# A change to a kernel

A Trainium2 kernel in raw Bass. Each change is traced through the code before it is run; then its result is given, and at the end why.

## The inputs

From the reference program:

~~~python
kernel_name = 'mk_gnn_preln_d4_gnn_r8_8c3d23'
_drawn_inputs = setup_inputs
~~~

## The kernel

This version passes the check below. Parts that the changes do not touch are left out, as marked.

~~~python
import concourse.bass as bass
from concourse import mybir
from contextlib import ExitStack
class Steps:
    def __init__(self, eng, sem):
        self.eng, self.sem, self.base, self.k = eng, sem, 0, 0
    def at(self, base):
        self.base, self.k = base, 0
    def __call__(self, ins):
# ... lines 10 to 15 stand in the diff
                      L2_gnn_upd_w2, L2_gnn_upd_b2, L2_gnn_ln_gamma, L2_gnn_ln_beta, L3_gnn_W, L3_gnn_a, out):
    f32, i32 = mybir.dt.float32, mybir.dt.int32
    ALU, ACT, AX = mybir.AluOpType, mybir.ActivationFunctionType, mybir.AxisListType
    P = 128
    N, F = x.shape
    E, ED = edge_attr_64.shape
    GD = L2_gnn_global_state.shape[0]
    HEADS, HF = L3_gnn_a.shape[0], F // L3_gnn_a.shape[0]
    U = 7
    NT = U * -(-N // (P * U))
    NI = NT // U
    NFULL, NTAIL = N // P, N % P
    G = 8
    PAIRS = -(-E // (2 * G * P))
    NG, ET = 2 * PAIRS, 2 * PAIRS * G
    EFULL, ETAIL = E // P, E % P
    NW = NT * P + P
# ... lines 33 to 42 stand in the diff
            return ctx.enter_context(nc.sbuf_tensor(name, shape, dt))
        X = sb("X", [P, NT, F])
        acc = sb("acc", [P, 2, NW])
        rcnt = sb("rcnt", [P, NW])
        Hflat = sb("Hbuf", [P, 2 * NT * P])
        Hbuf = Hflat[:, :].rearrange("p (k n) -> p k n", k=2)
        scol = Hflat[:, 0:NW]
        work = sb("work", [P, 8192])
        srcI = sb("srcI", [P, ET], i32)
        dstF = sb("dstF", [P, ET])
        dl = sb("dl", [P, ET])
        base0 = sb("base0", [P, NG])
        baseF = sb("baseF", [P, NG])
        baseI = sb("baseI", [1, NG], i32)
        step = sb("step", [P, 1])
        sweeps = sb("sweeps", [1, 4], i32)
        idx = sb("idx", [P, 2, G], i32)
# ... lines 60 to 63 left out
        ones = sb("ones", [P, P])
        ident = sb("ident", [P, P])
        small = sb("small", [P, 8])
        dwin = sb("dwin", [P, 2, HEADS])
        PS = [ctx.enter_context(nc.psum_tensor(f"ps{i}", [P, 2, 512], f32)) for i in range(4)]
# ... lines 69 to 73 left out
        def W(name):
            return wt[:, W_NAMES.index(name), :]
        iota = W("iota")
# ... lines 77 to 83 left out
        onehot = work[:, 4096:5120].rearrange("p (j f) -> p j f", j=G)
        bufB = work[:, 5120:6144].rearrange("p (j f) -> p j f", j=G)
        bufC = work[:, 6144:7168].rearrange("p (j f) -> p j f", j=G)
        ea = work[:, 7168:8192].rearrange("p (s c) -> p s c", s=2)
        st = work[:, 0:2 * U * F].rearrange("p (a o f) -> p a o f", a=U, o=2)
# ... lines 89 to 96 left out
        def phase():
            s, mine = ExitStack(), []
            uid = phase.n
            phase.n += 1
            def sem(name):
                mine.append(nc.alloc_semaphore(f"{name}_{uid}"))
                return mine[-1]
            s.callback(nc.all_engine_barrier)
            s.callback(lambda: nc.clear_and_free_semaphores(mine))
            return s, sem
        phase.n = 0
        def prepare():
            s, sem = phase()
            with s:
                loaded, indices, filled, pads = sem("loaded"), sem("indices"), sem("filled"), sem("pads")
                steps, asfloat, turned, kept, made = (sem("vector_steps"), sem("asfloat"), sem("turned"), sem("kept"),
                                                      sem("made"))
# ... lines 114 to 132 left out
                with nc.Block() as block:
                    @block.sync
                    def _(sp):
# ... lines 136 to 147 left out
                                             v[EFULL * P:E].rearrange("(o c) -> o c", o=1)).then_inc(indices, 16)
                                n += 1
                        prepare.n_idx = n
# ... lines 151 to 156 stand in the diff
                        if NTAIL:
                            load(X[0:NTAIL, NFULL, :], x[NFULL * P:N, :])
                        load(W("m1n"), L2_gnn_msg_w1[0:F, :])
# ... lines 160 to 173 left out
                        for o in range(2):
                            load(cols[:, B1 + o:B1 + o + 1], L1_gnn_b1[o * P:(o + 1) * P].rearrange("(f o) -> f o", o=1))
                            load(cols[:, B2 + o:B2 + o + 1], L1_gnn_b2[o * P:(o + 1) * P].rearrange("(f o) -> f o", o=1))
                        load(ub1, L2_gnn_upd_b1.rearrange("(f o) -> f o", o=1))
# ... lines 178 to 187 stand in the diff
                    def _(pool):
                        pool.iota(iota, [[1, P]], base=0, channel_multiplier=0,
                                  allow_small_or_imprecise_dtypes=True).then_inc(pads, 1)
                        pool.iota(small[:, 0:1], [[0, 1]], base=0, channel_multiplier=1,
                                  allow_small_or_imprecise_dtypes=True).then_inc(pads, 1)
                    @block.vector
                    def _(dve):
# ... lines 195 to 200 stand in the diff
                        dve.memset(ablk, 0.0)
                        dve.memset(zero4, 0.0)
                        dve.memset(ones[:, :], 1.0)
# ... lines 204 to 256 left out
                    def _(pe):
# ... lines 258 to 275 left out
                        pe.wait_ge(filled, 2)
                        pe.matmul(PS[1][:, 1, 0:NG], ones[0:1, :], base0[0:1, :], start=True, stop=True).then_inc(made, 1)
                        pe.wait_ge(filled, 3)
# ... lines 279 to 284 stand in the diff
            gbuf = {"wide": g256, "attention": g132}.get(kind, g128)
            with s:
                base_ready, idx_ready, used, hot = sem("base_ready"), sem("idx_ready"), sem("groups_used"), sem("onehot_ready")
                gathered = [sem(f"gathered{k}") for k in range(2)]
                side = [sem(f"side_loaded{k}") for k in range(2)]
                gate, steps, added, summed = sem("gate"), sem("vector_steps"), sem("added"), sem("summed")
                turned, copied, hidden, relu_done, start = (sem("turned"), sem("copied"), sem("hidden"), sem("relu_done"),
                                                            sem("start"))
                logit, colmax, topped, spread, shift, weighted, scaled, wide_w, wsteps = (
                    sem("dst_logits"), sem("colmax"), sem("topped"), sem("spread"), sem("shift"), sem("weights_ready"),
                    sem("scaled"), sem("weights_spread"), sem("rescale_ready"))
# ... lines 296 to 304 stand in the diff
                        count = pool.value_load(sweeps[0:1, 0:1], min_val=1, max_val=NT)
                        with pool.Fori(0, count) as sw:
                            with pool.Fori(0, PAIRS) as i:
                                for k in range(2):
                                    n = sw * NG + 2 * i + k
                                    pool.wait_ge(idx_ready, n + 1)
                                    pool.wait_ge(used, n + 1)
                                    pool.sem_inc(gate)
                                    for j in range(G):
                                        pool.indirect_dma_start(
                                            gbuf[:, k, j, :], None, table,
                                            bass.IndirectOffsetOnAxis(ap=idx[:, k, j:j + 1], axis=0)
                                        ).then_inc(gathered[k], 16)
# ... lines 318 to 322 left out
                            def load(n, t, k, tiles, tail):
                                sp.wait_ge(used, n + 1)
                                to = ea[:, k, :].rearrange("p (j c) -> p j c", c=ED)
                                if tiles:
                                    sp.dma_start(to[:, 0:tiles, :], eat[:, bass.ds(t, tiles), :]).then_inc(side[k], 16)
                                else:
                                    sp.sem_inc(side[k], 16)
                                if tail:
                                    sp.dma_start(to[0:ETAIL, tiles, :], edge_attr_64[EFULL * P:E, :]).then_inc(side[k], 16)
                                else:
                                    sp.sem_inc(side[k], 16)
# ... lines 334 to 353 left out
                    def _(act):
                        count = act.value_load(sweeps[0:1, 0:1], min_val=1, max_val=NT)
                        with act.Fori(0, count) as sw:
# ... lines 357 to 366 stand in the diff
                                        act.wait_ge(turned, n + 1)
                                        act.copy(bufB[:, 0:4, :], PS[1][:, 0, :].rearrange("p (j f) -> p j f", j=4)
                                                 ).then_inc(copied, 1)
# ... lines 370 to 386 left out
                    def _(pe):
                        count = pe.value_load(sweeps[0:1, 0:1], min_val=1, max_val=NT)
                        pe.sem_inc(used, 2)
                        with pe.Fori(0, count) as sw:
                            with pe.Fori(0, PAIRS) as i:
                                for k in range(2):
# ... lines 393 to 431 left out
                                    else:
                                        pe.wait_ge(gathered[k], (G * 16) * (m + 1))
                                        lhs = [gbuf[:, k]]
                                    for j in range(G):
                                        if kind == "message" and j % 4 == 0:
# ... lines 437 to 443 stand in the diff
                    @block.vector
                    def _(dve):
                        link = Steps(dve, steps)
# ... lines 447 to 456 left out
                        with dve.Fori(0, count) as sw:
# ... lines 458 to 469 left out
                            with dve.Fori(0, PAIRS) as i:
                                for k in range(2):
# ... lines 472 to 510 left out
                                    dve.wait_ge(used, n + 3)
                                    dve.wait_ge(added, n + 1)
                                    link(dve.tensor_tensor(acc[:, 0:halves, bass.ds(win, P)], acc[:, 0:halves, bass.ds(win, P)],
# ... lines 514 to 526 stand in the diff
                steps, var, root = sem("vector_steps"), sem("var"), sem("root")
                me, mo = stats[:, :, 1], stats[:, :, 4]
                with nc.Block() as block:
                    @block.vector
                    def _(dve):
# ... lines 532 to 543 left out
                        link(dve.scalar_tensor_tensor(out=nb, in0=mean, scalar=-1.0, in1=r, op0=ALU.mult, op1=ALU.mult))
                    @block.scalar
# ... lines 546 to 553 stand in the diff
            with s:
                normed, turned, copied, proj, evac = sem("normed"), sem("turned"), sem("copied"), sem("proj"), sem("evac")
                moved = sem("moved")
                stored = [sem(f"stored{a}") for a in range(U)]
                stored2 = [sem(f"stored_d{a}") for a in range(U)] if kind == "attention" else None
                width = {"plain": F, "message": F, "attention": TW}[kind]
# ... lines 560 to 606 stand in the diff
                                        pe.matmul(to, ones[0:1, :], rows[0:1, 1, :], start=False, stop=True).then_inc(proj, 1)
                                    else:
                                        pe.matmul(PS[2 + a % 2][:, 0, 0:F + 2 * HEADS], hs[:, a, :], wext[:, :],
                                                  start=True, stop=True).then_inc(proj, 1)
# ... lines 611 to 628 stand in the diff
                                of = hn[:, a, :] if kind == "plain" else nm[:, a, 0:width]
                                sp.dma_start(table[bass.ds(t * P, P), :], of).then_inc(stored[a], 16)
                                if kind == "attention":
                                    sp.dma_start(T_DST[bass.ds(t * P, P), :], nm[:, a, TW:TW + HEADS]).then_inc(stored2[a], 16)
                        for a in range(U):
                            sp.wait_ge(stored[a], 16 * NI)
                            if kind == "attention":
                                sp.wait_ge(stored2[a], 16 * NI)
        def nodes(kind):
            s, sem = phase()
            with s:
                meaned, dense, act1, dense2, act2, turned, taken, moved, steps = (
# ... lines 641 to 653 stand in the diff
                    "update": [[("w2u", (acc, 0)), ("u1h", (Hbuf, 0))]],
                }.get(kind)
                bias = {"l0": [B0], "conv1": [B1, B1 + 1], "conv2": [B2, B2 + 1], "update": [CU]}.get(kind)
                with nc.Block() as block:
                    @block.vector
                    def _(dve):
# ... lines 660 to 667 left out
                        if kind == "final":
# ... lines 669 to 673 left out
                            link(dve.tensor_scalar(acc[:, 1, :], acc[:, 1, :], ATT_EPS, None, ALU.add))
                            link(dve.reciprocal(acc[:, 1, :], acc[:, 1, :]))
# ... lines 676 to 687 stand in the diff
                            for a in range(U):
                                t = i * U + a
# ... lines 690 to 695 left out
                                if kind == "conv3":
                                    R = Hbuf[:, 0, bass.ds(t * P, P)]
                                    link(dve.tensor_tensor(tmp[:, a, :], PS[2 + a % 2][:, 0, 0:F], R, ALU.add))
                                    dve.scalar_tensor_tensor(out=Xt, in0=tmp[:, a, :], scalar=0.0, in1=Xt, op0=ALU.max,
                                                             op1=ALU.add).then_inc(taken, 1)
                                    dve.wait_ge(taken, t + 1)
# ... lines 702 to 708 stand in the diff
                                if kind == "update":
                                    Y = Hbuf[:, 1, bass.ds(t * P, P)]
                                    dve.tensor_copy(Y, PS[2 + a % 2][:, 0, 0:F]).then_inc(taken, 1)
# ... lines 712 to 714 left out
                    def _(act):
                        if kind == "final":
# ... lines 717 to 729 stand in the diff
                                    last.then_inc(act1, 1)
                                    if kind == "update":
                                        act.wait_ge(dense2, t + 1)
                                        act.activation(st[:, a, 1, :], PS[a % 2][:, 1, 0:P], ACT.Identity,
                                                       bias=cols[:, UB2:UB2 + 1]).then_inc(act2, 1)
# ... lines 735 to 749 stand in the diff
                                    sp.dma_start(table[bass.ds(t * P, P), :], nm[:, a, 0:width]).then_inc(stored[a], 16)
                            for a in range(U):
                                sp.wait_ge(stored[a], 16 * NI)
# ... lines 753 to 768 stand in the diff
                                        pe.matmul(to[:, 0, 0:F], st[:, a, q, :], W(f"c3l{q}0"), start=q == 0, stop=q == 1)
                                    for q in range(2):
# ... lines 771 to 775 left out
                                else:
                                    last = pe.transpose(to[:, 0, 0:P], st[:, a, int(kind == "update"), :], ident[:, :])
                                last.then_inc(turned, 1)
                            for a in range(U):
# ... lines 780 to 791 stand in the diff
                                    last.then_inc(dense, 1)
                                    if kind == "update":
# ... lines 794 to 800 left out
        def add_update():
            moments()
            s, sem = phase()
            with s:
                loaded, z, steps = sem("loaded"), sem("z"), sem("vector_steps")
                with nc.Block() as block:
                    @block.sync
                    def _(sp):
                        for to, v in ((gamma, L2_gnn_ln_gamma), (beta, L2_gnn_ln_beta)):
# ... lines 810 to 826 stand in the diff
                                Xt = X[:, bass.ds(t, 1), :].rearrange("p o f -> p (o f)")
                                dve.wait_ge(z, t + 1)
                                link(dve.tensor_tensor(tmp[:, a, :], tmp[:, a, :], gamma, ALU.mult))
                                link(dve.tensor_tensor(tmp[:, a, :], tmp[:, a, :], beta, ALU.add))
                                link(dve.tensor_tensor(Xt, Xt, tmp[:, a, :], ALU.add))
                                link(dve.bn_stats(stats[:, bass.ds(t, 1), :].rearrange("p o c -> p (o c)"), Xt))
        def write_out():
            s, sem = phase()
            with s:
                stored = sem("out_stored")
                with nc.Block() as block:
                    @block.sync
                    def _(sp):
                        sp.dma_start(out[0:NFULL * P, :].rearrange("(t p) f -> p t f", p=P), X[:, 0:NFULL, :]).then_inc(stored, 16)
                        if NTAIL:
                            sp.dma_start(out[NFULL * P:N, :], X[0:NTAIL, NFULL, :]).then_inc(stored, 16)
# ... lines 843 to 849 stand in the diff
        nodes("conv1")
        edges("wide", T_C2)
# ... lines 852 to 882 left out
~~~

## The check

Each version is built for the chip and then run in the instruction-level simulator with its race detector on. The run must end, and the outputs must be finite and agree with the reference within bounds. A version can fail by a data race, a semaphore race, a deadlock, NaN or inf, wrong values, a read of memory that it has not written, or a refusal by the build. The simulator fills memory that was never written with NaN and refuses most reads of bytes that still belong to an earlier tile.

## Change 1, to the kernel above

~~~diff
--- before.py
+++ after.py
@@ -10,6 +10,14 @@
         self.k += 1
         ins.then_inc(self.sem, 1)
         self.eng.wait_ge(self.sem, self.base + self.k)
+def iterations(eng, n):
+    yield 0
+    if n > 1:
+        with eng.Fori(1, n) as i:
+            yield i
+def after(eng, sem, value):
+    if not isinstance(value, int) or value > 0:
+        eng.wait_ge(sem, value)
 def bass_gnn_preln_d4(nc, x, src, dst, edge_attr_64, L0_gnn_W, L0_gnn_b, L1_gnn_W1l, L1_gnn_b1, L1_gnn_W1r,
                       L1_gnn_W2l, L1_gnn_b2, L1_gnn_W2r, L1_gnn_W3l, L1_gnn_b3, L1_gnn_W3r, L2_gnn_global_state,
                       L2_gnn_msg_w1, L2_gnn_msg_b1, L2_gnn_msg_w2, L2_gnn_msg_b2, L2_gnn_upd_w1, L2_gnn_upd_b1,
@@ -33,10 +41,12 @@
     QB = -(-ET // P)
     TW = F + HEADS
     LN_EPS, ATT_EPS, SLOPE, FAR = 1e-5, 1e-8, 0.2, -1e30
-    T128 = [nc.dram_tensor(f"table_{n}", [NT * P, F], f32, kind="Internal").ap() for n in ("l0", "c1", "c3", "msg")]
-    T_L0, T_C1, T_C3, T_MSG = T128
+    T_C1, T_C3, T_MSG = [nc.dram_tensor(f"table_{n}", [NT * P, F], f32, kind="Internal").ap() for n in ("c1", "c3", "msg")]
+    T_L0 = nc.dram_tensor("table_l0", [NW, F], f32, kind="Internal").ap()
     T_C2 = nc.dram_tensor("table_c2", [NT * P, 2 * F], f32, kind="Internal").ap()
     T_ATT = nc.dram_tensor("table_att", [NT * P, TW], f32, kind="Internal").ap()
+    NACC = 4
+    T_PART = [nc.dram_tensor(f"sum_by_source_{q}", [NT * P + P, F], f32, kind="Internal").ap() for q in range(NACC)]
     T_DST = nc.dram_tensor("table_dst_logits", [NW, HEADS], f32, kind="Internal").ap()
     with ExitStack() as ctx:
         def sb(name, shape, dt=f32):
@@ -151,6 +161,9 @@
                         m = 0
                         def load(o, i):
                             sp.dma_start(o, i).then_inc(loaded, 16)
+                        for q in range(NACC):
+                            sp.dma_start(T_PART[q].rearrange("(t p) f -> p t f", p=P),
+                                         acc[:, 0, :].rearrange("p (t f) -> p t f", f=P)).then_inc(zeroed, 16)
                         for b, (w, r, c) in enumerate(natural):
                             load(nat[:, b, :], w[r * P:(r + 1) * P, c * P:(c + 1) * P])
                         load(X[:, 0:NFULL, :], x[0:NFULL * P, :].rearrange("(t p) f -> p t f", p=P))
@@ -178,10 +191,11 @@
                         load(cols[:, UB2:UB2 + 1], L2_gnn_upd_b2.rearrange("(f o) -> f o", o=1))
                         load(rows[0:1, 0, :], L1_gnn_b3.rearrange("(o f) -> o f", o=1))
                         load(rows[0:1, 1, :], L2_gnn_msg_b1.rearrange("(o f) -> o f", o=1))
+                        sp.dma_start(T_L0[NT * P:NT * P + P, :], acc[:, 0, 0:F]).then_inc(zeroed, 16)
                         for t in range(NT + 1):
                             if t >= NFULL:
                                 sp.dma_start(T_DST[t * P:(t + 1) * P, :], zero4).then_inc(zeroed, 16)
-                        sp.wait_ge(zeroed, 16 * (NT + 1 - NFULL))
+                        sp.wait_ge(zeroed, 16 * (NT + 1 - NFULL + NACC + 1))
                     n_idx = 2 * sum(min(P, EFULL - q * P) > 0 for q in range(QB)) + 2 * (ETAIL > 0)
                     n_load = (NB + 1 + (NTAIL > 0) + 8 + 2 * HEADS + 2 + 1 + 4 + 2 + 2)
                     @block.gpsimd
@@ -195,6 +209,7 @@
                         link = Steps(dve, steps)
                         dve.memset(rawI[:, 0, :, :], 0)
                         dve.memset(rawI[:, 1, :, :], -4096)
+                        dve.memset(acc[:, 0, :], 0.0)
                         dve.memset(X[:, NFULL:NT, :], 0.0)
                         dve.memset(W("m1a"), 0.0)
                         dve.memset(W("m1b"), 0.0)
@@ -279,6 +294,165 @@
                         pe.transpose(PS[2][0:1, 0, 0:P], small[:, 2:3], ident[:, :]).then_inc(made, 1)
                         pe.wait_ge(filled, 4)
                         pe.matmul(PS[3][:, 0, 0:1], ones[0:1, :], small[0:1, 3:4], start=True, stop=True).then_inc(made, 1)
+        def reverse_edges():
+            s, sem = phase()
+            with s:
+                base_ready, used, hot, gate, steps, added = (sem("base_ready"), sem("groups_used"), sem("onehot_ready"),
+                                                             sem("gate"), sem("vector_steps"), sem("added"))
+                window = [sem(f"window_rows{k}") for k in range(2)]
+                scattered = [sem(f"scattered{q}") for q in range(NACC)]
+                spread, same_ready, mixed, copied, summed, out_ready, idx_ready, taken, start = (
+                    sem("sources_spread"), sem("same_ready"), sem("mixed"), sem("mixed_copied"), sem("summed"),
+                    sem("rows_ready"), sem("idx_ready"), sem("rows_scattered"), sem("degrees"))
+                hwin = work[:, 0:2 * F].rearrange("p (k f) -> p k f", k=2)
+                rows_out = work[:, 256:256 + G * F].rearrange("p (j f) -> p j f", j=G)
+                same = work[:, 2304:3328].rearrange("p (j f) -> p j f", j=G)
+                lead = work[:, 3328:3328 + 2 * G].rearrange("p (k j) -> p k j", k=2)
+                below = work[:, 3392:3392 + P]
+                trash = work[:, 3584:3585]
+                diag = bufC
+                mixT = bufB
+                def halves_of(v):
+                    return v[:, :, :].rearrange("p (q j) f -> p q (j f)", q=2)
+                with nc.Block() as block:
+                    @block.gpsimd
+                    def _(pool):
+                        pool.iota(small[:, 0:1], [[0, 1]], base=0, channel_multiplier=1,
+                                  allow_small_or_imprecise_dtypes=True).then_inc(start, 1)
+                        count = pool.value_load(sweeps[0:1, 0:1], min_val=1, max_val=NT)
+                        with pool.Fori(0, count) as sw:
+                            with pool.Fori(0, NG) as g:
+                                n = sw * NG + g
+                                pool.wait_ge(out_ready, 2 * n + 2)
+                                pool.wait_ge(idx_ready, n + 1)
+                                pool.sem_inc(gate)
+                                for j in range(G):
+                                    q = j % NACC
+                                    pool.indirect_dma_start(T_PART[q], bass.IndirectOffsetOnAxis(ap=idx[:, 0, j:j + 1], axis=0),
+                                                            rows_out[:, j, :], None, compute_op=ALU.add
+                                                            ).then_inc(scattered[q], 16)
+                                    pool.wait_ge(scattered[(j + 1) % NACC], 32 * n + 16 * ((j + 1) // NACC)) if j + 1 >= NACC else None
+                                    pool.sem_inc(gate)
+                                for q in range(NACC):
+                                    pool.wait_ge(scattered[q], 32 * n + 32)
+                                pool.sem_inc(taken)
+                    @block.sync
+                    def _(sp):
+                        count = sp.value_load(sweeps[0:1, 0:1], min_val=1, max_val=NT)
+                        with sp.Fori(0, count) as sw:
+                            sp.wait_ge(base_ready, sw + 1)
+                            sp.sem_inc(gate)
+                            with sp.Fori(0, PAIRS) as i:
+                                for k in range(2):
+                                    n = sw * NG + 2 * i + k
+                                    at = sp.value_load(baseI[0:1, bass.ds(2 * i + k, 1)], min_val=0, max_val=NW - P)
+                                    sp.wait_ge(used, n + 1)
+                                    sp.dma_start(hwin[:, k, :], T_L0[bass.ds(at, P), :]).then_inc(window[k], 16)
+                    @block.tensor
+                    def _(pe):
+                        count = pe.value_load(sweeps[0:1, 0:1], min_val=1, max_val=NT)
+                        pe.sem_inc(used, 2)
+                        with pe.Fori(0, count) as sw:
+                            with pe.Fori(0, PAIRS) as i:
+                                for k in range(2):
+                                    n = sw * NG + 2 * i + k
+                                    pe.wait_ge(hot, n + 1)
+                                    for j in range(G):
+                                        last = pe.matmul(PS[1][:, j // 4, (j % 4) * P:(j % 4 + 1) * P], ones[:, :],
+                                                         diag[:, j, :], start=True, stop=True)
+                                    last.then_inc(spread, 1)
+                                    for j in range(G):
+                                        pe.matmul(PS[0][:, 0, k * P:(k + 1) * P], ones[:, :], onehot[:, j, :],
+                                                  start=j == 0, stop=j == G - 1)
+                                    pe.wait_ge(same_ready, n + 1)
+                                    for j in range(G):
+                                        last = pe.matmul(PS[2][:, j // 4, (j % 4) * P:(j % 4 + 1) * P], onehot[:, j, :],
+                                                         same[:, j, :], start=True, stop=True)
+                                        if j % 4 == 3:
+                                            last.then_inc(mixed, 1)
+                                    pe.wait_ge(window[k], 16 * (sw * PAIRS + i + 1))
+                                    for j in range(G):
+                                        if j % 4 == 0:
+                                            pe.wait_ge(copied, 2 * n + j // 4 + 1)
+                                        last = pe.matmul(PS[3][:, j // 4, (j % 4) * P:(j % 4 + 1) * P], mixT[:, j, :],
+                                                         hwin[:, k, :], start=True, stop=True)
+                                        if j % 4 == 3:
+                                            last.then_inc(summed, 1)
+                                    pe.wait_ge(summed, 2 * n + 2)
+                                    pe.sem_inc(used)
+                    @block.scalar
+                    def _(act):
+                        count = act.value_load(sweeps[0:1, 0:1], min_val=1, max_val=NT)
+                        act.wait_ge(base_ready, 1)
+                        act.sem_inc(taken)
+                        with act.Fori(0, count) as sw:
+                            with act.Fori(0, NG) as g:
+                                n = sw * NG + g
+                                for q in range(2):
+                                    act.wait_ge(mixed, 2 * n + q + 1)
+                                    act.copy(halves_of(mixT)[:, q, :], PS[2][:, q, :]).then_inc(copied, 1)
+                                act.wait_ge(taken, n + 1)
+                                for q in range(2):
+                                    act.wait_ge(summed, 2 * n + q + 1)
+                                    act.copy(halves_of(rows_out)[:, q, :], PS[3][:, q, :]).then_inc(out_ready, 1)
+                    @block.vector
+                    def _(dve):
+                        link = Steps(dve, steps)
+                        dve.memset(acc[:, 1, :], 0.0)
+                        dve.wait_ge(start, 1)
+                        dve.tensor_scalar(below, iota, small[:, 0:1], None, ALU.is_lt)
+                        dve.tensor_scalar(trash, small[:, 0:1], float(NT * P), None, ALU.add)
+                        link(dve.tensor_copy(baseF[:, :], base0[:, :]))
+                        dve.sem_inc(added)
+                        count = dve.value_load(sweeps[0:1, 0:1], min_val=1, max_val=NT)
+                        at = dve.alloc_register("degree_window")
+                        SPS, SPG = 3, 8
+                        with dve.Fori(0, count) as sw:
+                            link.at(1 + sw * (SPS + NG * SPG))
+                            d3, s3 = (v[:, :].rearrange("p (g j) -> p g j", j=G) for v in (dl, dstF))
+                            link(dve.tensor_copy(baseI[0:1, :], baseF[0:1, :]))
+                            link(dve.tensor_tensor(d3, s3, baseF[:, :].unsqueeze(2).to_broadcast([P, NG, G]), ALU.subtract))
+                            link(dve.tensor_tensor(baseF[:, :], baseF[:, :], step[:, :].to_broadcast([P, NG]), ALU.add))
+                            dve.sem_inc(base_ready)
+                            with dve.Fori(0, PAIRS) as i:
+                                for k in range(2):
+                                    gi = 2 * i + k
+                                    n = sw * NG + gi
+                                    link.at(1 + SPS + sw * SPS + n * SPG)
+                                    source = srcI[:, bass.ds(gi * G, G)]
+                                    full = [P, G, P]
+                                    link(dve.tensor_tensor(onehot[:, :, :], iota.unsqueeze(1).to_broadcast(full),
+                                                           dl[:, bass.ds(gi * G, G)].unsqueeze(2).to_broadcast(full),
+                                                           ALU.is_equal))
+                                    link(dve.tensor_tensor(diag[:, :, :], ident[:, :].unsqueeze(1).to_broadcast(full),
+                                                           source.unsqueeze(2).to_broadcast(full), ALU.mult))
+                                    dve.sem_inc(hot)
+                                    dve.load(at, baseI[0:1, bass.ds(gi, 1)])
+                                    win = dve.snap(at, min_val=0, max_val=NW - P)
+                                    dve.wait_ge(spread, n + 1)
+                                    link(dve.tensor_tensor(same[:, :, :],
+                                                           PS[1][:, :, :].rearrange("p q (j f) -> p (q j) f", f=P),
+                                                           source.unsqueeze(2).to_broadcast(full), ALU.is_equal))
+                                    dve.sem_inc(same_ready)
+                                    link(dve.tensor_tensor(diag[:, :, :], same[:, :, :],
+                                                           below.unsqueeze(1).to_broadcast(full), ALU.mult))
+                                    link(dve.tensor_reduce(lead[:, 0, :], diag[:, :, :], AX.X, ALU.max))
+                                    link(dve.tensor_tensor(lead[:, 1, :], trash.to_broadcast([P, G]), source, ALU.subtract))
+                                    link(dve.tensor_tensor(lead[:, 1, :], lead[:, 1, :], lead[:, 0, :], ALU.mult))
+                                    dve.wait_ge(taken, n + 1)
+                                    dve.tensor_tensor(idx[:, 0, :], lead[:, 1, :], source, ALU.add).then_inc(idx_ready, 1)
+                                    dve.wait_ge(used, n + 3)
+                                    dve.wait_ge(added, n + 1)
+                                    link(dve.tensor_tensor(acc[:, 1, bass.ds(win, P)], acc[:, 1, bass.ds(win, P)],
+                                                           PS[0][:, 0, k * P:(k + 1) * P], ALU.add))
+                                    dve.sem_inc(added)
+                                    assert link.k == SPG
+                        dve.tensor_scalar(rcnt[:, :], acc[:, 1, :], 1.0, None, ALU.max).then_inc(start, 1)
+                        dve.wait_ge(start, 2)
+                        dve.reciprocal(rcnt[:, :], rcnt[:, :]).then_inc(start, 1)
+                        dve.wait_ge(start, 3)
+                        dve.scalar_tensor_tensor(out=rcnt[:, :], in0=acc[:, 1, :], scalar=0.5, in1=rcnt[:, :],
+                                                 op0=ALU.is_ge, op1=ALU.mult)
         def edges(kind, table):
             s, sem = phase()
             halves = 1 if kind in ("sum", "message") else 2
@@ -296,9 +470,6 @@
                 aggA = PS[0]
                 pen = rcnt
                 Gw = bufB
-                def groups(eng, body, last_by_itself=False):
-                    count = eng.value_load(sweeps[0:1, 0:1], min_val=1, max_val=NT)
-                    return count
                 with nc.Block() as block:
                     @block.gpsimd
                     def _(pool):
@@ -357,10 +528,8 @@
                             with act.Fori(0, PAIRS) as i:
                                 for k in range(2):
                                     n = sw * NG + 2 * i + k
-                                    act.wait_ge(gathered[k], (sw * PAIRS + i) * (G * 16))
+                                    act.wait_ge(used, n + 1)
                                     act.copy(idx[:, k, :], srcI[:, bass.ds((2 * i + k) * G, G)]).then_inc(idx_ready, 1)
-                                    if i is None:
-                                        pass
                                 for k in range(2):
                                     n = sw * NG + 2 * i + k
                                     if kind == "message":
@@ -437,7 +606,7 @@
                                             pe.wait_ge(relu_done, 2 * n + j // 4 + 1)
                                         last = pe.matmul(A, lhs[0][:, j, 0:P], onehot[:, j, :], start=j == 0, stop=j == G - 1)
                                         if halves == 2:
-                                            two = (ones[:, :] if kind == "count" else gbuf[:, k, j, P:2 * P] if kind == "wide"
+                                            two = (gbuf[:, k, j, P:2 * P] if kind == "wide"
                                                    else bufA[:, j, :])
                                             last = pe.matmul(B, two, onehot[:, j, :], start=j == 0, stop=j == G - 1)
                                     last.then_inc(used, 1)
@@ -514,13 +683,6 @@
                                                            aggA[:, 0:halves, k * P:(k + 1) * P], ALU.add))
                                     dve.sem_inc(added)
                                     assert link.k == SPG
-                        if kind == "count":
-                            dve.tensor_scalar(rcnt[:, :], acc[:, 1, :], 1.0, None, ALU.max).then_inc(start, 1)
-                            dve.wait_ge(start, 1)
-                            dve.reciprocal(rcnt[:, :], rcnt[:, :]).then_inc(start, 1)
-                            dve.wait_ge(start, 2)
-                            dve.scalar_tensor_tensor(out=rcnt[:, :], in0=acc[:, 1, :], scalar=0.5, in1=rcnt[:, :],
-                                                     op0=ALU.is_ge, op1=ALU.mult)
         def moments():
             s, sem = phase()
             with s:
@@ -546,8 +708,6 @@
                     def _(act):
                         act.wait_ge(var, 1)
                         act.activation(ln[:, 2, :], ln[:, 4, :], ACT.Sqrt, bias=cols[:, EPSC:EPSC + 1]).then_inc(root, 1)
-        def by_tiles(table):
-            return table.rearrange("(t p) f -> p t f", p=P)
         def normalise(kind, table):
             moments()
             s, sem = phase()
@@ -560,47 +720,41 @@
                 with nc.Block() as block:
                     @block.scalar
                     def _(act):
-                        with act.Fori(0, NI) as i:
+                        for i in iterations(act, NI):
                             for a in range(U):
                                 t = i * U + a
-                                act.wait_ge(turned, i * U)
+                                after(act, turned, i * U)
                                 if kind == "plain":
-                                    act.wait_ge(stored[a], 16 * i)
+                                    after(act, stored[a], 16 * i)
                                 act.activation(hn[:, a, :], X[:, bass.ds(t, 1), :].rearrange("p o f -> p (o f)"), ACT.Relu,
                                                bias=ln[:, 3, bass.ds(t, 1)], scale=ln[:, 2, bass.ds(t, 1)]
                                                ).then_inc(normed, 1)
                             for a in range(U):
                                 t = i * U + a
                                 act.wait_ge(turned, t + 1)
-                                act.wait_ge(moved, i * U)
-                                act.wait_ge(proj, i * U)
+                                after(act, moved, i * U)
+                                after(act, proj, i * U)
                                 act.copy(hs[:, a, :], PS[a % 2][:, 0, 0:P]).then_inc(copied, 1)
                     @block.gpsimd
                     def _(pool):
-                        with pool.Fori(0, NI) as i:
+                        for i in iterations(pool, NI):
                             for a in range(U):
                                 t = i * U + a
                                 pool.wait_ge(copied, t + 1)
                                 pool.tensor_copy(Hbuf[:, 0, bass.ds(t * P, P)], hs[:, a, :]).then_inc(moved, 1)
                     @block.tensor
                     def _(pe):
-                        with pe.Fori(0, NI) as i:
+                        for i in iterations(pe, NI):
                             for a in range(U):
                                 t = i * U + a
                                 pe.wait_ge(normed, t + 1)
-                                if a >= 2:
-                                    pe.wait_ge(copied, t - 1)
-                                else:
-                                    pe.wait_ge(copied, i * U)
+                                after(pe, copied, t - 1 if a >= 2 else i * U)
                                 pe.transpose(PS[a % 2][:, 0, 0:P], hn[:, a, :], ident[:, :]).then_inc(turned, 1)
                                 if kind == "plain":
                                     pe.sem_inc(proj)
                                 else:
                                     pe.wait_ge(copied, t + 1)
-                                    if a >= 2:
-                                        pe.wait_ge(evac, t - 1)
-                                    else:
-                                        pe.wait_ge(evac, i * U)
+                                    after(pe, evac, t - 1 if a >= 2 else i * U)
                                     if kind == "message":
                                         to = PS[2 + a % 2][:, 0, 0:F]
                                         pe.matmul(to, hs[:, a, :], W("m1n"), start=True, stop=False)
@@ -611,18 +765,18 @@
                     @block.vector
                     def _(dve):
                         if kind != "plain":
-                            with dve.Fori(0, NI) as i:
+                            for i in iterations(dve, NI):
                                 for a in range(U):
                                     t = i * U + a
                                     dve.wait_ge(proj, t + 1)
-                                    dve.wait_ge(stored[a], 16 * i)
+                                    after(dve, stored[a], 16 * i)
                                     if kind == "attention":
-                                        dve.wait_ge(stored2[a], 16 * i)
+                                        after(dve, stored2[a], 16 * i)
                                     w = F if kind == "message" else F + 2 * HEADS
                                     dve.tensor_copy(nm[:, a, 0:w], PS[2 + a % 2][:, 0, 0:w]).then_inc(evac, 1)
                     @block.sync
                     def _(sp):
-                        with sp.Fori(0, NI) as i:
+                        for i in iterations(sp, NI):
                             for a in range(U):
                                 t = i * U + a
                                 sp.wait_ge(normed if kind == "plain" else evac, t + 1)
@@ -641,13 +795,14 @@
                     sem("meaned"), sem("dense"), sem("act1"), sem("dense2"), sem("act2"), sem("turned"), sem("taken"),
                     sem("moved"), sem("vector_steps"))
                 stored = [sem(f"stored{a}") for a in range(U)]
+                parts = work[:, 3584:7168].rearrange("p (a q f) -> p a q f", a=U, q=NACC)
                 outs = {"conv1": 2, "conv2": 2}.get(kind, 1)
                 ins_ = 2 if kind == "conv2" else 1
                 width = {"conv1": 2 * F, "conv2": F}.get(kind, 0)
                 table = {"conv1": T_C2, "conv2": T_C3}.get(kind)
                 hasdense = kind in ("l0", "conv1", "conv2", "update")
                 terms = {
-                    "l0": [[("l0x", (Hbuf, 0)), ("l0a", (acc, 0))]],
+                    "l0": [[("l0x", (Hbuf, 0))]],
                     "conv1": [[(f"c1l0{o}", (acc, 0)), (f"c1r0{o}", (Hbuf, 0))] for o in range(2)],
                     "conv2": [[(f"c2l{q}{o}", (acc, q)) for q in range(2)] + [(f"c2r{q}{o}", (Hbuf, q)) for q in range(2)]
                               for o in range(2)],
@@ -676,12 +831,12 @@
                         dve.sem_inc(meaned)
                         k0 = link.k
                         per = {"l0": 1, "conv3": 1, "update": 1, "final": 0}.get(kind, 0) * U
-                        with dve.Fori(0, NI) as i:
+                        for i in iterations(dve, NI):
                             link.at(k0 + i * per)
                             if kind in ("conv3", "final"):
                                 for a in range(U):
                                     t = i * U + a
-                                    dve.wait_ge(turned, i * U)
+                                    after(dve, turned, i * U)
                                     other = rcnt if kind == "conv3" else acc[:, 1, :]
                                     dve.tensor_tensor(st[:, a, 0, :], acc[:, 0, bass.ds(t * P, P)],
                                                       other[:, bass.ds(t * P, P)], ALU.mult).then_inc(act1, 1)
@@ -702,7 +857,7 @@
                                 if kind in ("l0", "conv3"):
                                     dve.bn_stats(stats[:, bass.ds(t, 1), :].rearrange("p o c -> p (o c)"), Xt)
                                 if kind in ("conv1", "conv2"):
-                                    dve.wait_ge(stored[a], 16 * i)
+                                    after(dve, stored[a], 16 * i)
                                     dve.tensor_copy(nm[:, a, 0:width], PS[2 + a % 2][:, 0, 0:width]).then_inc(taken, 1)
                                     if kind == "conv2":
                                         dve.tensor_copy(Hbuf[:, 0, bass.ds(t * P, P)], PS[2 + a % 2][:, 1, 0:F]).then_inc(moved, 1)
@@ -717,13 +872,17 @@
                             act.wait_ge(meaned, 1)
                             act.activation(scol, scol, ACT.Exp).then_inc(act1, 1)
                         if hasdense:
-                            with act.Fori(0, NI) as i:
+                            for i in iterations(act, NI):
                                 for a in range(U):
                                     t = i * U + a
+                                    if kind == "l0":
+                                        act.wait_ge(dense2, t + 1)
+                                        after(act, dense, i * U)
+                                        act.copy(st[:, a, 1, :], PS[a % 2][:, 1, 0:P]).then_inc(act2, 1)
                                     act.wait_ge(dense, t + 1)
-                                    act.wait_ge(turned, i * U)
+                                    after(act, turned, i * U)
                                     if kind == "conv1":
-                                        act.wait_ge(moved, i * U)
+                                        after(act, moved, i * U)
                                     for o in range(outs):
                                         last = act.activation(st[:, a, o, :], PS[a % 2][:, o, 0:P], ACT.Relu,
                                                               bias=cols[:, bias[o]:bias[o] + 1])
@@ -735,15 +894,22 @@
                     @block.gpsimd
                     def _(pool):
                         if kind == "conv1":
-                            with pool.Fori(0, NI) as i:
+                            for i in iterations(pool, NI):
                                 for a in range(U):
                                     t = i * U + a
                                     pool.wait_ge(act1, t + 1)
                                     pool.tensor_copy(Hbuf[:, :, bass.ds(t * P, P)], st[:, a, :, :]).then_inc(moved, 1)
                     @block.sync
                     def _(sp):
+                        if kind == "l0":
+                            for i in iterations(sp, NI):
+                                for a in range(U):
+                                    t = i * U + a
+                                    after(sp, dense2, i * U)
+                                    for q in range(NACC):
+                                        sp.dma_start(parts[:, a, q, :], T_PART[q][bass.ds(t * P, P), :]).then_inc(stored[a], 16)
                         if width:
-                            with sp.Fori(0, NI) as i:
+                            for i in iterations(sp, NI):
                                 for a in range(U):
                                     t = i * U + a
                                     sp.wait_ge(taken, t + 1)
@@ -753,16 +919,16 @@
                     @block.tensor
                     def _(pe):
                         pe.wait_ge(meaned, 2 if kind == "final" else 1)
-                        with pe.Fori(0, NI) as i:
+                        for i in iterations(pe, NI):
                             def back(a):
                                 t = i * U + a
                                 if kind == "update":
                                     pe.wait_ge(act2, t + 1)
                                 else:
                                     pe.wait_ge(act1, t + 1 + (kind == "final"))
-                                pe.wait_ge(taken, t - 1 if a >= 2 else i * U)
+                                after(pe, taken, t - 1 if a >= 2 else i * U)
                                 if kind == "conv2":
-                                    pe.wait_ge(moved, t - 1 if a >= 2 else i * U)
+                                    after(pe, moved, t - 1 if a >= 2 else i * U)
                                 to = PS[2 + a % 2]
                                 if kind == "conv2":
                                     for q in range(2):
@@ -780,12 +946,22 @@
                                 t = i * U + a
                                 if hasdense:
                                     done = act2 if kind == "update" else act1
-                                    pe.wait_ge(done, t - 1 if a >= 2 else i * U)
+                                    if kind == "l0":
+                                        pe.wait_ge(stored[a], (i + 1) * (16 * NACC))
+                                        after(pe, act2, t - 1 if a >= 2 else i * U)
+                                        for q in range(NACC):
+                                            last = pe.matmul(PS[a % 2][:, 1, 0:P], parts[:, a, q, :], ident[:, :],
+                                                             start=q == 0, stop=q == NACC - 1)
+                                        last.then_inc(dense2, 1)
+                                    after(pe, done, t - 1 if a >= 2 else i * U)
                                     for o in range(outs):
                                         for q, (w, (buf, half)) in enumerate(terms[o]):
-                                            end = q == len(terms[o]) - 1 and kind != "update"
+                                            end = q == len(terms[o]) - 1 and kind not in ("update", "l0")
                                             last = pe.matmul(PS[a % 2][:, o, 0:P], W(w), buf[:, half, bass.ds(t * P, P)],
                                                              start=q == 0, stop=end)
+                                    if kind == "l0":
+                                        pe.wait_ge(act2, t + 1)
+                                        last = pe.matmul(PS[a % 2][:, 0, 0:P], W("l0a"), st[:, a, 1, :], start=False, stop=True)
                                     if kind == "update":
                                         last = pe.matmul(PS[a % 2][:, 0, 0:P], rows[0:1, 2, :], acc[0:1, 1, bass.ds(t * P, P)],
                                                          start=False, stop=True)
@@ -810,17 +986,17 @@
                             sp.dma_start(to, v.rearrange("(o f) -> o f", o=1).to_broadcast([P, F])).then_inc(loaded, 16)
                     @block.scalar
                     def _(act):
-                        with act.Fori(0, NI) as i:
+                        for i in iterations(act, NI):
                             for a in range(U):
                                 t = i * U + a
-                                act.wait_ge(steps, i * (4 * U))
+                                after(act, steps, i * (4 * U))
                                 act.activation(tmp[:, a, :], Hbuf[:, 1, bass.ds(t * P, P)], ACT.Identity,
                                                bias=ln[:, 3, bass.ds(t, 1)], scale=ln[:, 2, bass.ds(t, 1)]).then_inc(z, 1)
                     @block.vector
                     def _(dve):
                         link = Steps(dve, steps)
                         dve.wait_ge(loaded, 32)
-                        with dve.Fori(0, NI) as i:
+                        for i in iterations(dve, NI):
                             link.at(i * (4 * U))
                             for a in range(U):
                                 t = i * U + a
@@ -843,7 +1019,7 @@
                         sp.wait_ge(stored, 16 * (1 + (NTAIL > 0)))
         prepare()
         normalise("plain", T_L0)
-        edges("count", T_L0)
+        reverse_edges()
         nodes("l0")
         normalise("plain", T_C1)
         edges("sum", T_C1)
~~~

### Trace

1. Inventory, in diff order.
 - `iterations` and `after`: peel trip 0 and skip waits on 0.
 - DRAM: T_L0 grows to NW rows; four T_PART tables of NT*P+P rows.
 - `prepare`: zero DMAs from `acc[:, 0, :]`, the `zeroed` total, a new memset.
 - `reverse_edges`: new phase on work, idx, PS[0..3], acc half 1, rcnt.
 - `edges`: the act wait moves from `gathered` to `used`; the count kind goes.
 - `normalise`, `nodes`, `add_update`: loops rewritten.
 - `nodes("l0")`: loads `parts`, sums them in PS[a%2] bank 1, adds l0a from st.
 - The call `edges("count")` becomes `reverse_edges()`.

2. Loops. Trip 0 has integer i=0: `after(pe, copied, t - 1 if a >= 2 else i * U)` gives no wait for a=0,1 and copied>=1 for a=2. Then `Fori(1, n)` gives i=1: 7 for a=0, 8 for a=2. These are the old values, and only waits on 0 vanish. The generator keeps the `with` open across the body. Closed.

3. `prepare`. Does the T_PART DMA read acc before its memset? The sp lines printed ahead of it hold no wait. The same queue later loads `X[0:NTAIL, NFULL, :]`, which overlaps the X memset standing after the acc memset; the wait would be among lines 136 to 147, left out, so this order is not shown. Shapes: acc half 0 is NW=(NT+1)*128 columns, and T_PART has (NT+1)*128 rows. `zeroed` receives 4+1+(NT+1-NFULL) DMAs, matching the wait. T_L0 rows from NT*P get zeros and the rest come from `normalise`, so a window at NW-P reads written rows.

4. Scatter order. Group n=0: j=0..3 go to T_PART[0..3]. After j=3 the wait is scattered[0]>=16, then j=4 writes T_PART[0]. After j=7 it is scattered[0]>=32, then all four reach 32 before `taken`. For n=5 the base is 160 and the pattern repeats. The Trainium skill warns that accumulating DMAs touching the same bytes lose updates; each table has one in flight, so none overlap.

5. Are indices unique within one DMA? `below` is f<p, `same` marks equal sources, and lead is 1 for every edge after the first of its source. idx = source + (trash - source)*lead, with trash=NT*128+p distinct per partition. First occurrences have distinct sources, so no row repeats. The first row carries the sum: mixT[c,f] counts edges with dst c and f's source, and mixT.T @ hwin sums them. The compute add is issued from GpSimd, which the skill requires.

6. Handshakes in `reverse_edges`. `used` starts at 2; sp waits 1, 2, 3 for n=0, 1, 2, so hwin[0] is reloaded only after group 0. dve waits used>=n+3 before its acc add, so onehot and diag of n+1 follow all PE reads of n. diag is rewritten mid-group after `spread`. `taken` is 1 from act, then grows after each scatter, and guards idx and rows_out. baseI's rewrite next sweep follows the last sp load through window, PE, used. There is no cycle: hot, spread, same_ready, mixed, copied, summed, out_ready, scatter. The gate is never waited on.

7. Step counts. Per group: onehot, diag, same, diag, reduce, lead, lead, acc, which is 8=SPG; per sweep 3=SPS; one link before. `link.at(1 + 3 + sw*3 + n*8)` agrees for n=0 (4), and for sw=1, n=NG (7+8*NG).

8. PSUM. PS[2] bank 0 is read by act while PE fills bank 1. PS[2] of n+1 follows copied 2n+2. PS[3] of n+1 waits copied 2n+3, and that copy stands behind act's PS[3] reads of n on a strict FIFO engine. PS[0] halves share bank 0, but group k=0 is closed and read before the next start. No conflict.

9. work columns: hwin 0-256, rows_out 256-1280, same 2304-3328, lead to 3344, below 3392-3520, trash 3584, onehot 4096-5120, bufB and bufC to 7168. Disjoint.

10. `edges`: act now waits used>=n+1. For n=2 that is 3, PE done with group 0, whose matmuls consumed the gathered rows. idx reuse stays ordered.

11. `nodes("l0")`. parts is 7*4*128=3584 columns, 3584-7168; st is 0-1792. sp reloads after dense2>=7i; PE waits stored[a]>=64(i+1), all four DMAs. PE t=0 sums parts to bank 1, dense2=1; act copies, act2=1; PE adds l0a, dense=1; act applies Relu. For t=2, act2>=1 frees bank 1. st half 1 is rewritten after dense>=7i. No deadlock. Other views of work (lines 89 to 96) are left out.

12. Meaning. The old l0 gathered h[src] and summed by dst; the new one adds h[dst] to row src. These agree only if the edge list holds each edge's reverse equally often. The generator is not printed beyond `_drawn_inputs = setup_inputs`, which hints that the drawn inputs are reworked afterwards. The names `reverse_edges` and `sum_by_source` fit a symmetric list, and degrees are still counted by dst. The printed lines cannot settle this. Any scaling of acc for l0 in lines 660 to 667 is also left out.

13. Weighing. No ordering, capacity or count fault followed from the printed lines. The riskiest new access is the repeated add into T_PART[q], closed by `pool.wait_ge(scattered[(j + 1) % NACC], ...)`. What remains is wrong values should the reversed sums not agree with the reference. The forecast is a pass, with that doubt standing.

Verdict before the run: it passes the check (chance of passing: 66 in 100).

### Result

The version passed the check.

## Why change 1 passed

A near version failed with a data race:

~~~text
PsumBankConflict: PSUM bank conflict (core 0): PE WRITE(ps2) and the earlier DVE READ(ps2) both use PSUM bank 4, partitions 0-31, and nothing orders them: the earlier instruction is DVE instruction #1083 and engine PE is only synchronized with DVE instructions through #1081.
Prior Instruction I-1615 : DVE TensorTensor wait:S[turned_4]>=7 out=[dt.float32@X_set+768:[[6272, 128], [1, 128]]] in=[dt.float32@X_set+768:[[6272, 128], [1, 128]], dt.float32@ps2_set:[[1024, 128], [1, 128]]] op=AluOpType.add  update:S[taken_4]++1
[cut]
~~~

From that version to this one:

~~~diff
--- before.py
+++ after.py
@@ -749,5 +749,5 @@
                                 t = i * U + a
                                 pe.wait_ge(normed, t + 1)
-                                after(pe, copied, t - 1)
+                                after(pe, copied, t - 1 if a >= 2 else i * U)
                                 pe.transpose(PS[a % 2][:, 0, 0:P], hn[:, a, :], ident[:, :]).then_inc(turned, 1)
                                 if kind == "plain":
@@ -755,5 +755,5 @@
                                 else:
                                     pe.wait_ge(copied, t + 1)
-                                    after(pe, evac, t - 1)
+                                    after(pe, evac, t - 1 if a >= 2 else i * U)
                                     if kind == "message":
                                         to = PS[2 + a % 2][:, 0, 0:F]
@@ -927,7 +927,7 @@
                                 else:
                                     pe.wait_ge(act1, t + 1 + (kind == "final"))
-                                after(pe, taken, t - 1)
+                                after(pe, taken, t - 1 if a >= 2 else i * U)
                                 if kind == "conv2":
-                                    after(pe, moved, t - 1)
+                                    after(pe, moved, t - 1 if a >= 2 else i * U)
                                 to = PS[2 + a % 2]
                                 if kind == "conv2":
@@ -949,10 +949,10 @@
                                     if kind == "l0":
                                         pe.wait_ge(stored[a], (i + 1) * (16 * NACC))
-                                        after(pe, act2, t - 1)
+                                        after(pe, act2, t - 1 if a >= 2 else i * U)
                                         for q in range(NACC):
                                             last = pe.matmul(PS[a % 2][:, 1, 0:P], parts[:, a, q, :], ident[:, :],
                                                              start=q == 0, stop=q == NACC - 1)
                                         last.then_inc(dense2, 1)
-                                    after(pe, done, t - 1)
+                                    after(pe, done, t - 1 if a >= 2 else i * U)
                                     for o in range(outs):
                                         for q, (w, (buf, half)) in enumerate(terms[o]):
~~~

The tightest place is the reuse of `PS[2 + a % 2]` across trips. U = 7 is odd, so a = 6 and the next trip's a = 0 both use PS[2]. `after(pe, taken, t - 1 if a >= 2 else i * U)` asks for taken >= 7 at t = 7, so the read at t = 6 has finished. For a >= 2 the bank's last reader is t - 2, and `t - 1` covers it.

The near version used `t - 1` throughout: 6 at t = 7, which covers only t = 0 to 5. Its message fits. The DVE add waits for turned_4 >= 7, touches `X_set+768` (6 × 128, so t = 6) and increments taken_4; PE was synchronized only through #1081, while the add is #1083. Counting phases makes suffix 4 `nodes("l0")`; the PE write is likely the transpose in `back(0)` of trip 1, which the message does not identify. The deciding rule is in the PSUM page and the message: two engines on one bank and quadrant must be ordered.

The kernel before the change had the same value in `pe.wait_ge(taken, t - 1 if a >= 2 else i * U)`. The near version's other changed waits are not shown failing. In `normalise`, `pe.wait_ge(normed, t + 1)` already implies the copies of the earlier trips, because ScalarE is strict FIFO.

On a chip. No chip run of this version is shown, and a pass in the simulator leaves that open.

The trace in hindsight. Step 2 worked the same expression on the `copied` wait: its 7 for a = 0 is the value that the near version's `taken` wait lacked. It closed on "These are the old values" without noting that a = 6 and the next a = 0 share a bank, and step 11 did not run trip 1 at a = 0 either. Step 4's scatter counts, 16 then 32, and base 160 at n = 5 recount correctly. The pass settles for this run the doubts of step 3 (acc memset before the zero DMAs) and step 12 (reversed sums agree with the reference). Steps 3, 11 and 12 rested partly on left-out lines. Whether the edge list is symmetric by construction is still not printed.

To carry over. When an unrolled loop alternates two PSUM buffers by `a % 2` and the unroll count is odd, run the first trip-to-trip step by hand: the last and the next first index share a buffer, so `t - 1` falls one short there.
